# Graph network: relational messages, sparse experts, graph attention and a gated MLP

A Trainium2 kernel in Tile, and a series of changes to it. Each change is traced through the code, then its result is given.

The kernel keeps 3125 nodes in `xr` as 25 tiles of 125 rows and sorts 50000 edges by destination with two rounds of indirect scatters through DRAM, giving 416 chunks of 128 edge slots. For each chunk GpSimd gathers source rows, VectorE builds a one-hot matrix, TensorE sums the messages in PSUM, and `add_chunks` adds the result to the tile that `value_load` reads from `tile_i`. A top-2 expert block follows, then two graph-attention layers whose per-destination maximum comes from segmented scans, then an MLP with gated experts that stores `out`. Tile derives the semaphores from tile accesses; `after_all` adds the dependencies from each sorted load to all 400 scatters. Pools open and close block by block, so their sizes set what SBUF and PSUM must hold at each point.

## The inputs

The reference program's inputs, by name, type and shape:

~~~text
x: float32 [3125, 256]
src: int32 [50000]
dst: int32 [50000]
edge_type_16: int32 [50000]
edge_weight1: float32 [50000, 1]
L0_gnn_weight: float32 [16, 256, 256]
L0_ffn_gate_w: float32 [256, 16]
L0_ffn_gate_b: float32 [16]
L0_ffn_w1: float32 [16, 256, 512]
L0_ffn_w2: float32 [16, 256, 512]
L0_ffn_w3: float32 [16, 512, 256]
L1_gnn_W1: float32 [256, 256]
L1_gnn_a_src1: float32 [8, 32]
L1_gnn_a_dst1: float32 [8, 32]
L1_gnn_b1: float32 [256]
L1_gnn_W2: float32 [256, 256]
L1_gnn_a_src2: float32 [8, 32]
L1_gnn_a_dst2: float32 [8, 32]
L1_gnn_b2: float32 [256]
L1_ffn_sW1: float32 [256, 256]
L1_ffn_sb1: float32 [256]
L1_ffn_sW2: float32 [256, 128]
L1_ffn_sb2: float32 [128]
L1_ffn_sW3: float32 [128, 256]
L1_ffn_sb3: float32 [256]
L1_ffn_eW1: float32 [4, 256, 128]
L1_ffn_eb1: float32 [4, 128]
L1_ffn_eW2: float32 [4, 128, 64]
L1_ffn_eb2: float32 [4, 64]
L1_ffn_eW3: float32 [4, 64, 256]
L1_ffn_eb3: float32 [4, 256]
L1_ffn_gW: float32 [256, 4]
L1_ffn_gb: float32 [4]
~~~

## The kernel

This version passes the check below.

~~~python
from contextlib import ExitStack
import concourse.bass as bass
import concourse.tile as tile
from concourse import mybir
from concourse._compat import with_exitstack
F32 = mybir.dt.float32
BF16 = mybir.dt.bfloat16
I32 = mybir.dt.int32
AF = mybir.ActivationFunctionType
OP = mybir.AluOpType
AX = mybir.AxisListType
PSUM = bass.MemoryType.PSUM
DRAM = bass.MemoryType.DRAM
N = 3125
T = 25
R = 125
D = 256
E = 50000
J = E // R
RELS = 16
H = 8
HD = 32
NC = 416
NG = 4
CG = NC // NG
VB = 5
NEG = -1.0e38
EPS = 1e-5
@with_exitstack
def gnn_kernel(ctx: ExitStack, tc: tile.TileContext, a: dict, out: bass.AP):
    nc = tc.nc
    const = ctx.enter_context(tc.tile_pool(name="const", bufs=1))
    keep = ctx.enter_context(tc.tile_pool(name="keep", bufs=1))
    dram = ctx.enter_context(tc.tile_pool(name="dram", bufs=1, space=DRAM))
    iota_i = const.tile([128, 128], I32, name="iota_i")
    nc.gpsimd.iota(iota_i, pattern=[[1, 128]], base=0, channel_multiplier=-1)
    ident = const.tile([128, 128], F32, name="ident")
    nc.vector.tensor_scalar(ident, iota_i, 0.0, None, op0=OP.is_equal)
    before = const.tile([128, 128], F32, name="before")
    nc.vector.tensor_scalar(before, iota_i, 0.0, None, op0=OP.is_gt)
    iota_r = const.tile([128, 128], F32, name="iota_r")
    nc.gpsimd.iota(iota_r, pattern=[[1, 128]], base=0, channel_multiplier=0,
                   allow_small_or_imprecise_dtypes=True)
    iota_c = const.tile([128, NC], F32, name="iota_c")
    nc.gpsimd.iota(iota_c, pattern=[[1, NC]], base=0, channel_multiplier=0,
                   allow_small_or_imprecise_dtypes=True)
    iota_p = const.tile([128, 1], F32, name="iota_p")
    nc.gpsimd.iota(iota_p, pattern=[[0, 1]], base=0, channel_multiplier=1,
                   allow_small_or_imprecise_dtypes=True)
    ones = const.tile([128, 128], F32, name="ones")
    nc.vector.memset(ones, 1.0)
    x_nodes = a["x"].rearrange("(t d) f -> d t f", d=R)
    out_nodes = out.rearrange("(t d) f -> d t f", d=R)
    xr = keep.tile([R, T, D], F32, name="xr")
    for t in range(0, T, 5):
        nc.sync.dma_start(xr[:, t:t + 5, :], x_nodes[:, t:t + 5, :])
    def transpose_nodes(src, xT, psum, t0, nt):
        for k in range(2):
            p = psum.tile([128, 4 * R], F32, name="ptr", bufs=2)
            for t in range(nt):
                nc.tensor.transpose(p[:, t * R:(t + 1) * R], src[:, t, k * 128:(k + 1) * 128],
                                    ident[:R, :R])
            nc.scalar.copy(xT[:, k, t0 * R:(t0 + nt) * R], p[:, :nt * R])
    def layernorm_T(pool, psum, xT):
        for t0 in range(0, T, 4):
            nt = min(4, T - t0)
            x = xr[:, t0:t0 + nt, :]
            st = pool.tile([R, 4, 4], F32, name="ln_st", bufs=2)
            xc = pool.tile([R, 4, D], F32, name="ln_xc", bufs=2)
            sq = pool.tile([R, D], F32, name="ln_sq", bufs=2)
            nc.vector.tensor_reduce(st[:, :nt, 0:1], x, AX.X, OP.add)
            nc.vector.tensor_scalar(st[:, :nt, 1:2], st[:, :nt, 0:1], 1.0 / D, None, op0=OP.mult)
            nc.vector.tensor_sub(xc[:, :nt, :], x, st[:, :nt, 1:2].to_broadcast([R, nt, D]))
            for t in range(nt):
                nc.scalar.activation(sq, xc[:, t, :], AF.Square, accum_out=st[:, t, 2:3])
            nc.vector.tensor_scalar(st[:, :nt, 2:3], st[:, :nt, 2:3], 1.0 / D, EPS, op0=OP.mult, op1=OP.add)
            nc.scalar.activation(st[:, :nt, 3:4], st[:, :nt, 2:3], AF.Sqrt)
            nc.vector.reciprocal(st[:, :nt, 3:4], st[:, :nt, 3:4])
            nc.vector.tensor_mul(xc[:, :nt, :], xc[:, :nt, :], st[:, :nt, 3:4].to_broadcast([R, nt, D]))
            transpose_nodes(xc, xT, psum, t0, nt)
    src_i = keep.tile([128, NC], I32, name="src_i")
    rg_i = keep.tile([128, NC], I32, name="rg_i")
    lo_f = keep.tile([128, NC], F32, name="lo_f")
    w_f = keep.tile([128, NC], F32, name="w_f")
    tile_i = keep.tile([1, NC], I32, name="tile_i")
    tile_oh = keep.tile([T, NC], F32, name="tile_oh")
    lo_rows = dram.tile([NC, 128], F32, name="lo_rows")
    def gather(dst, table, idx):
        return nc.gpsimd.indirect_dma_start(
            out=dst, out_offset=None, in_=table,
            in_offset=bass.IndirectOffsetOnAxis(ap=idx, axis=0))
    def scatter_all(table, idx, rec, key):
        made = []
        for j in range(J):
            s = nc.gpsimd.indirect_dma_start(
                out=table, out_offset=bass.IndirectOffsetOnAxis(ap=idx[:, j:j + 1], axis=0),
                in_=rec[:, j, :], in_offset=None)
            if j:
                tc.declare_no_dep(s.ins, group=key, reason="distinct rows")
            tc.add_to_no_dep_group(key, s.ins)
            made.append(s.ins)
        return made
    def after_all(load, scatters):
        for s in scatters:
            tc.add_manual_dep(load.ins, s.name,
                              mybir.DependencyInfo(mybir.DependencyClass.Sync, mybir.DependencyReason.DATA),
                              reason="every scattered row")
    def add_chunks(message, acc):
        with tc.manual_schedule(engines={mybir.EngineType.DVE}):
            ahead = [message(c) for c in range(2)]
            for c in range(NC):
                if c + 2 < NC:
                    ahead.append(message(c + 2))
                t = nc.vector.value_load(tile_i[0:1, c:c + 1], min_val=0, max_val=T - 1)
                dst = acc[:, bass.ds(t, 1), :]
                nc.vector.tensor_add(dst, dst, ahead.pop(0)[:, None, :])
    def positions(pool, psum, key, nb, padded):
        counts = pool.tile([R, nb], F32, name=f"counts{nb}")
        for v0 in range(0, nb, VB):
            m = pool.tile([R, VB, J], BF16, name="m", bufs=2)
            for v in range(VB):
                nc.vector.tensor_scalar(m[:, v, :], key, float(v0 + v), None, op0=OP.is_equal)
            nc.vector.tensor_reduce(counts[:, v0:v0 + VB], m, AX.X, OP.add)
        p_tot = psum.tile([128, nb], F32, name="p_tot")
        nc.tensor.matmul(p_tot, ones[:R, :], counts, start=True, stop=True)
        p_bef = psum.tile([R, nb], F32, name="p_bef")
        nc.tensor.matmul(p_bef, before[:R, :R], counts, start=True, stop=True)
        tot = pool.tile([128, nb], F32, name=f"tot{nb}")
        nc.vector.tensor_copy(tot, p_tot)
        unit = 1.0
        if padded:
            ti = pool.tile([128, nb], I32, name="ti")
            nc.vector.tensor_scalar(ti, tot, 127.0, None, op0=OP.add)
            nc.vector.tensor_scalar(ti, ti, 7, None, op0=OP.arith_shift_right)
            nc.vector.tensor_copy(tot, ti)
            unit = 128.0
        first = pool.tile([128, nb], F32, name=f"first{nb}")
        nc.vector.tensor_tensor_scan(first, ones[:, :nb], tot, 0.0, OP.mult, OP.add)
        nc.vector.tensor_sub(first, first, tot)
        base = pool.tile([R, nb], F32, name=f"base{nb}")
        nc.vector.scalar_tensor_tensor(base, first[:R, :], unit, p_bef, op0=OP.mult, op1=OP.add)
        nc.vector.tensor_scalar(base, base, -1.0, None, op0=OP.add)
        pos = pool.tile([R, J], F32, name="pos", bufs=2)
        nc.vector.memset(pos, 0.0)
        for v0 in range(0, nb, VB):
            m = pool.tile([R, VB, J], BF16, name="m", bufs=2)
            for v in range(VB):
                nc.vector.tensor_scalar(m[:, v, :], key, float(v0 + v), None, op0=OP.is_equal)
            run = pool.tile([R, VB, J], F32, name="run", bufs=2)
            nc.vector.tensor_tensor_scan(run.rearrange("p v j -> p (v j)"), flags,
                                         m.rearrange("p v j -> p (v j)"), 0.0, OP.mult, OP.add)
            for v in range(VB):
                nc.vector.scalar_tensor_tensor(run[:, v, :], run[:, v, :], base[:, v0 + v:v0 + v + 1],
                                               m[:, v, :], op0=OP.add, op1=OP.mult)
            part = pool.tile([R, J], F32, name="part", bufs=2)
            nc.vector.tensor_reduce(part, run.rearrange("p v j -> p j v"), AX.X, OP.add)
            nc.vector.tensor_add(pos, pos, part)
        return pos, first
    def tile_of(pool, dst):
        qi = pool.tile([R, J], I32, name="qi", bufs=2)
        nc.vector.tensor_scalar(qi, dst, 4195.0, None, op0=OP.mult)
        nc.vector.tensor_scalar(qi, qi, 19, None, op0=OP.arith_shift_right)
        hi = pool.tile([R, J], F32, name="hi", bufs=2)
        nc.vector.tensor_copy(hi, qi)
        lo = pool.tile([R, J], F32, name="lo", bufs=2)
        nc.vector.scalar_tensor_tensor(lo, hi, -float(R), dst, op0=OP.mult, op1=OP.add)
        return hi, lo
    with ExitStack() as st:
        xTp = st.enter_context(tc.tile_pool(name="xT1", bufs=1))
        wk = st.enter_context(tc.tile_pool(name="wk1", bufs=1))
        sort = st.enter_context(ExitStack())
        srt = sort.enter_context(tc.tile_pool(name="srt", bufs=1))
        e_int = srt.tile([R, 3, J], I32, name="e_int")
        for k, name in enumerate(("src", "edge_type_16", "dst")):
            nc.sync.dma_start(e_int[:, k, :], a[name].rearrange("(p j) -> p j", p=R))
        e_w = srt.tile([R, J], F32, name="e_w")
        nc.sync.dma_start(e_w, a["edge_weight1"].rearrange("(p j) o -> p (j o)", p=R))
        w_rel = wk.tile([128, 2, RELS, D], F32, name="w_rel")
        for k in range(2):
            nc.sync.dma_start(w_rel[:, k], a["L0_gnn_weight"][:, k * 128:(k + 1) * 128, :]
                              .rearrange("r p o -> p r o"))
        rows1 = dram.tile([E, 4], F32, name="rows1")
        rows2 = dram.tile([128 * NC, 4], F32, name="rows2")
        table = dram.tile([N * RELS, D], F32, name="table")
        ps_t = st.enter_context(tc.tile_pool(name="ps_t", bufs=2, space=PSUM))
        xT = xTp.tile([128, 2, N], F32, name="xT")
        with tc.tile_pool(name="ln1", bufs=1) as ln:
            layernorm_T(ln, ps_t, xT)
        ps_s = st.enter_context(tc.tile_pool(name="ps_s", bufs=1, space=PSUM))
        flags = srt.tile([R, VB * J], BF16, name="flags")
        nc.vector.memset(flags, 1.0)
        nc.vector.memset(flags.rearrange("p (v j) -> p v j", v=VB)[:, :, 0:1], 0.0)
        blank = srt.tile([128, NC, 4], F32, name="blank", tag="slots")
        nc.gpsimd.memset(blank, 0.0)
        nc.gpsimd.memset(blank[:, :, 3:4], -1.0)
        nc.scalar.dma_start(rows2.rearrange("(q c) k -> q (c k)", q=128),
                            blank.rearrange("q c k -> q (c k)"))
        rec = srt.tile([R, J, 4], F32, name="rec", tag="edges")
        nc.vector.tensor_copy(rec[:, :, 0], e_int[:, 0, :])
        nc.vector.tensor_copy(rec[:, :, 1], e_int[:, 1, :])
        nc.vector.tensor_copy(rec[:, :, 2], e_w)
        nc.vector.tensor_copy(rec[:, :, 3], e_int[:, 2, :])
        _, lo = tile_of(srt, rec[:, :, 3])
        pos, _ = positions(srt, ps_s, lo, R, False)
        idx1 = srt.tile([R, J], I32, name="idx1")
        nc.vector.tensor_copy(idx1, pos)
        scattered = scatter_all(rows1, idx1, rec, "sort1")
        rec2 = srt.tile([R, J, 4], F32, name="rec2", tag="edges")
        load = nc.sync.dma_start(rec2.rearrange("p j k -> p (j k)"),
                                 rows1.rearrange("(p j) k -> p (j k)", p=R))
        after_all(load, scattered)
        hi, _ = tile_of(srt, rec2[:, :, 3])
        pos, first = positions(srt, ps_s, hi, T, True)
        pos_i = srt.tile([R, J], I32, name="pos_i")
        nc.vector.tensor_copy(pos_i, pos)
        c_i = srt.tile([R, J], I32, name="c_i")
        nc.vector.tensor_scalar(c_i, pos_i, 7, None, op0=OP.arith_shift_right)
        nc.vector.tensor_scalar(pos_i, pos_i, 127, None, op0=OP.bitwise_and)
        idx2 = srt.tile([R, J], I32, name="idx2")
        nc.vector.scalar_tensor_tensor(idx2, pos_i, float(NC), c_i, op0=OP.mult, op1=OP.add)
        scattered = scatter_all(rows2, idx2, rec2, "sort2")
        rec3 = srt.tile([128, NC, 4], F32, name="rec3", tag="slots")
        load = nc.sync.dma_start(rec3.rearrange("q c k -> q (c k)"),
                                 rows2.rearrange("(q c) k -> q (c k)", q=128))
        after_all(load, scattered)
        table_v = table.rearrange("(t d r) f -> t d (r f)", d=R, r=RELS)
        for t in range(T):
            for half in range(2):
                tr = wk.tile([R, RELS // 2 * D], F32, name="tr", bufs=2)
                for q in range(RELS // 4):
                    r0 = half * (RELS // 2) + 2 * q
                    p = ps_t.tile([R, 2 * D], F32, name="p_tr", bufs=3)
                    for k in range(2):
                        nc.tensor.matmul(p, xT[:, k, t * R:(t + 1) * R],
                                         w_rel[:, k, r0:r0 + 2, :].rearrange("p r o -> p (r o)"),
                                         start=(k == 0), stop=(k == 1))
                    nc.scalar.copy(tr[:, 2 * q * D:(2 * q + 2) * D], p)
                nc.sync.dma_start(table_v[t, :, half * (RELS // 2) * D:(half + 1) * (RELS // 2) * D], tr)
        tile_f = wk.tile([128, NC], F32, name="tile_f")
        nc.vector.memset(tile_f, 0.0)
        for t in range(1, T):
            nc.vector.scalar_tensor_tensor(tile_f, iota_c, first[:, t:t + 1], tile_f,
                                           op0=OP.is_ge, op1=OP.add)
        nc.vector.tensor_copy(tile_i, tile_f[0:1, :])
        nc.vector.tensor_scalar(tile_oh, tile_f[:T, :], iota_p[:T, :], None, op0=OP.is_equal)
        nc.vector.tensor_copy(src_i, rec3[:, :, 0])
        nc.vector.scalar_tensor_tensor(rg_i, rec3[:, :, 0], float(RELS), rec3[:, :, 1],
                                       op0=OP.mult, op1=OP.add)
        nc.vector.tensor_copy(w_f, rec3[:, :, 2])
        dst_f = keep.tile([128, NC], F32, name="dst_f")
        nc.vector.tensor_copy(dst_f, rec3[:, :, 3])
        nc.vector.scalar_tensor_tensor(lo_f, tile_f, -float(R), dst_f, op0=OP.mult, op1=OP.add)
        sort.close()
        def message(c):
            g = wk.tile([128, D], F32, name="g", bufs=8)
            gather(g, table, rg_i[:, c:c + 1])
            oh = wk.tile([128, R], F32, name="oh", bufs=4)
            nc.vector.tensor_scalar(oh, iota_r[:, :R], lo_f[:, c:c + 1], w_f[:, c:c + 1],
                                    op0=OP.is_equal, op1=OP.mult)
            p = ps_t.tile([R, D], F32, name="p_tr", bufs=3)
            nc.tensor.matmul(p, oh, g, start=True, stop=True)
            return p
        add_chunks(message, xr)
    keep2 = ctx.enter_context(tc.tile_pool(name="keep2", bufs=1))
    cut_f = keep2.tile([CG, NG * H * 128], BF16, name="cut_f")
    cut_b = keep2.tile([CG, NG * H * 128], BF16, name="cut_b")
    not_first = keep2.tile([CG, NG, 128], F32, name="not_first")
    not_last = keep2.tile([CG, NG, 128], F32, name="not_last")
    carry = keep2.tile([H, 4, NC], F32, name="carry")
    with ExitStack() as st:
        srt = st.enter_context(tc.tile_pool(name="chg", bufs=1))
        ps_t = st.enter_context(tc.tile_pool(name="ps_chg", bufs=2, space=PSUM))
        dst_c = srt.tile([CG, NG, 128], F32, name="dst_c")
        lo_c = srt.tile([CG, NG, 128], F32, name="lo_c")
        for s, d in ((dst_f, dst_c), (lo_f, lo_c)):
            p = ps_t.tile([128, NG, 128], F32, name="ptr", bufs=2)
            for g in range(NG):
                nc.tensor.transpose(p[:CG, g, :], s[:, g * CG:(g + 1) * CG], ident)
            nc.scalar.copy(d, p[:CG])
        nc.sync.dma_start(lo_rows.rearrange("(g c) q -> c g q", c=CG), lo_c)
        step = srt.tile([CG, NG, 128], F32, name="step")
        nc.vector.memset(step, NEG)
        nc.vector.tensor_tensor(step[:, :, 1:], dst_c[:, :, 1:], dst_c[:, :, :127], OP.not_equal)
        nc.vector.tensor_scalar(step[:, :, 1:], step[:, :, 1:], NEG, None, op0=OP.mult)
        cf = cut_f.rearrange("c (g h q) -> c g h q", g=NG, h=H)
        cb = cut_b.rearrange("c (g h q) -> c g h q", g=NG, h=H)
        nc.vector.memset(cut_b, NEG)
        for g in range(NG):
            nc.vector.tensor_copy(cf[:, g], step[:, g:g + 1, :].to_broadcast([CG, H, 128]))
            nc.vector.tensor_copy(cb[:, g, :, :127], step[:, g:g + 1, 1:].to_broadcast([CG, H, 127]))
            nc.vector.tensor_scalar(not_first[:, g, :], dst_c[:, g, :], dst_c[:, g, 0:1], NEG,
                                    op0=OP.not_equal, op1=OP.mult)
            nc.vector.tensor_scalar(not_last[:, g, :], dst_c[:, g, :], dst_c[:, g, 127:128], NEG,
                                    op0=OP.not_equal, op1=OP.mult)
        ends = []
        for q in (0, 127):
            pick = srt.tile([128, H], F32, name=f"pick{q}")
            nc.vector.tensor_scalar(pick, iota_p.to_broadcast([128, H]), float(q), None, op0=OP.is_equal)
            p = ps_t.tile([H, NC], F32, name="ptr", bufs=2)
            nc.tensor.matmul(p, pick, dst_f, start=True, stop=True)
            e = srt.tile([H, NC], F32, name=f"end{q}")
            nc.vector.tensor_copy(e, p)
            ends.append(e)
        one = srt.tile([H, NC], F32, name="one_dst")
        nc.vector.tensor_tensor(one, ends[0], ends[1], OP.is_equal)
        joins = srt.tile([H, NC + 1], F32, name="joins")
        nc.vector.memset(joins, 0.0)
        nc.vector.tensor_tensor(joins[:, 1:NC], ends[0][:, 1:], ends[1][:, :NC - 1], OP.is_equal)
        for k, j in ((0, joins[:, :NC]), (2, joins[:, 1:])):
            nc.vector.tensor_mul(carry[:, k, :], j, one)
            nc.vector.tensor_scalar(carry[:, k, :], carry[:, k, :], -NEG, NEG, op0=OP.mult, op1=OP.add)
            nc.vector.tensor_scalar(carry[:, k + 1, :], j, -NEG, NEG, op0=OP.mult, op1=OP.add)
    def top2(pool, p, n, rev):
        hot, val = [], []
        q = p
        for k in range(2):
            v = pool.tile([R, T, 1], F32, name=f"top_v{k}")
            nc.vector.tensor_reduce(v, q, AX.X, OP.max)
            o = pool.tile([R, T, n], F32, name=f"top_o{k}")
            nc.vector.tensor_tensor(o, q, v.to_broadcast([R, T, n]), OP.is_equal)
            nc.vector.tensor_mul(o, o, rev[:, None, :].to_broadcast([R, T, n]))
            b = pool.tile([R, T, 1], F32, name=f"top_b{k}")
            nc.vector.tensor_reduce(b, o, AX.X, OP.max)
            nc.vector.tensor_tensor(o, o, b.to_broadcast([R, T, n]), OP.is_equal)
            hot.append(o)
            val.append(v)
            if k == 0:
                q = pool.tile([R, T, n], F32, name="top_rest")
                nc.vector.scalar_tensor_tensor(q, o, -4.0, p, op0=OP.mult, op1=OP.add)
        return hot, val
    def gate_exp(pool, psum, xT, w, b, n):
        gw = pool.tile([128, 2, n], F32, name="gw")
        nc.sync.dma_start(gw, w.rearrange("(k p) e -> p k e", p=128))
        gb = pool.tile([1, n], F32, name="gb")
        nc.sync.dma_start(gb, b.rearrange("(o e) -> o e", o=1))
        p = psum.tile([R, T, n], F32, name="p_gate", bufs=1)
        for t in range(T):
            for k in range(2):
                nc.tensor.matmul(p[:, t, :], xT[:, k, t * R:(t + 1) * R], gw[:, k, :],
                                 start=(k == 0), stop=False)
            nc.tensor.matmul(p[:, t, :], ones[0:1, :R], gb, start=False, stop=True)
        m = pool.tile([R, T, 1], F32, name="gm")
        nc.vector.tensor_reduce(m, p, AX.X, OP.max)
        e = pool.tile([R, T, n], F32, name="ge")
        nc.vector.tensor_tensor(e, p, m.to_broadcast([R, T, n]), OP.subtract)
        nc.scalar.activation(e, e, AF.Exp)
        rev = pool.tile([R, n], F32, name="rev")
        nc.vector.tensor_scalar(rev, iota_r[:R, :n], -1.0, float(n), op0=OP.mult, op1=OP.add)
        return e, rev
    groups = [(0, 4), (4, 4), (8, 4), (12, 4), (16, 3), (19, 3), (22, 3)]
    with ExitStack() as st:
        pool = st.enter_context(tc.tile_pool(name="moe", bufs=1))
        n_e, hid = a["L0_ffn_w1"].shape[0], a["L0_ffn_w1"].shape[2]
        nh = hid // 128
        def load_expert(e):
            w12 = pool.tile([128, 2, 2, hid], F32, name="w12", bufs=3)
            for k, name in enumerate(("L0_ffn_w1", "L0_ffn_w2")):
                nc.sync.dma_start(w12[:, k], a[name][e].rearrange("(k p) h -> p k h", p=128))
            w3 = pool.tile([128, nh, D], F32, name="w3", bufs=3)
            nc.sync.dma_start(w3, a["L0_ffn_w3"][e].rearrange("(k p) o -> p k o", p=128))
            return w12, w3
        loaded = {e: load_expert(e) for e in range(2)}
        xT = pool.tile([128, 2, N], F32, name="xT")
        with tc.tile_pool(name="ps_ln", bufs=1, space=PSUM) as ps_ln:
            layernorm_T(pool, ps_ln, xT)
            e, rev = gate_exp(pool, ps_ln, xT, a["L0_ffn_gate_w"], a["L0_ffn_gate_b"], n_e)
        hot, val = top2(pool, e, n_e, rev)
        disp = pool.tile([R, T, n_e], F32, name="disp")
        nc.vector.tensor_mul(disp, hot[0], val[0].to_broadcast([R, T, n_e]))
        nc.vector.tensor_mul(hot[1], hot[1], val[1].to_broadcast([R, T, n_e]))
        nc.vector.tensor_add(disp, disp, hot[1])
        nc.vector.tensor_add(val[0], val[0], val[1])
        nc.vector.reciprocal(val[0], val[0])
        nc.vector.tensor_mul(disp, disp, val[0].to_broadcast([R, T, n_e]))
        psum = st.enter_context(tc.tile_pool(name="ps_moe", bufs=2, space=PSUM))
        for e in range(n_e):
            w12, w3 = loaded.pop(e)
            if e + 2 < n_e:
                loaded[e + 2] = load_expert(e + 2)
            for t0, nt in groups:
                n = nt * R
                hT = pool.tile([128, nh, 4 * R], F32, name="hT", bufs=2)
                for m in range(nh):
                    ph = []
                    for which in range(2):
                        p = psum.tile([128, 4 * R], F32, name=f"ph{which}", bufs=2)
                        for k in range(2):
                            nc.tensor.matmul(p[:, :n], w12[:, which, k, m * 128:(m + 1) * 128],
                                             xT[:, k, t0 * R:t0 * R + n], start=(k == 0), stop=(k == 1))
                        ph.append(p)
                    s = pool.tile([128, 4 * R], F32, name="silu", bufs=2)
                    nc.scalar.activation(s[:, :n], ph[0][:, :n], AF.Silu)
                    nc.vector.tensor_mul(hT[:, m, :n], s[:, :n], ph[1][:, :n])
                for t in range(nt):
                    p = psum.tile([R, D], F32, name="po", bufs=2)
                    for m in range(nh):
                        nc.tensor.matmul(p, hT[:, m, t * R:(t + 1) * R], w3[:, m, :],
                                         start=(m == 0), stop=(m == nh - 1))
                    nc.vector.scalar_tensor_tensor(xr[:, t0 + t, :], p, disp[:, t0 + t, e:e + 1],
                                                   xr[:, t0 + t, :], op0=OP.mult, op1=OP.add)
    def attention(pool, xT, w_name, s_name, d_name, l, finish):
        h_tab = dram.tile([N, D], F32, name=f"h_tab{l}")
        s_tab = dram.tile([N, H], F32, name=f"s_tab{l}")
        z = pool.tile([128, NC, H], F32, name="z")
        zm = pool.tile([128, NC, H], F32, name="zm")
        ad_e = pool.tile([128, NC, H], F32, name="ad_e")
        with ExitStack() as sub:
            sb = sub.enter_context(tc.tile_pool(name=f"at{l}", bufs=1))
            ps = sub.enter_context(tc.tile_pool(name=f"ps_at{l}", bufs=2, space=PSUM))
            wx = sb.tile([128, 2, D + 2 * H], F32, name="wx")
            nc.sync.dma_start(wx[:, :, :D], a[w_name].rearrange("(k p) o -> p k o", p=128))
            av = sb.tile([128, 2, 2], F32, name="av")
            for k, name in enumerate((s_name, d_name)):
                nc.sync.dma_start(av[:, :, k], a[name].rearrange("h c -> (h c)")
                                  .rearrange("(m p) -> p m", p=128),
                                  allow_slow_non_contiguous=True)
            head = sb.tile([128, 2, H], F32, name="head")
            for m in range(2):
                off = sb.tile([128, H], F32, name="off", bufs=2)
                nc.vector.tensor_scalar(off, iota_r[:, :H], -float(HD), iota_p, op0=OP.mult, op1=OP.add)
                nc.vector.tensor_scalar(off, off, 128.0 * m, None, op0=OP.add)
                up = sb.tile([128, H], F32, name="up", bufs=2)
                nc.vector.tensor_scalar(up, off, 0.0, None, op0=OP.is_ge)
                nc.vector.tensor_scalar(off, off, float(HD), None, op0=OP.is_lt)
                nc.vector.tensor_mul(head[:, m, :], off, up)
            ab = sb.tile([128, 2, 2, H], F32, name="ab")
            for m in range(2):
                for k in range(2):
                    nc.vector.tensor_scalar(ab[:, m, k, :], head[:, m, :], av[:, m, k:k + 1], None,
                                            op0=OP.mult)
            for k in range(2):
                wT = sb.tile([128, 2, 128], F32, name="wT", bufs=2)
                p = ps.tile([128, 2, 128], F32, name="pa")
                for m in range(2):
                    nc.tensor.transpose(p[:, m, :], wx[:, k, m * 128:(m + 1) * 128], ident)
                nc.scalar.copy(wT, p)
                p = ps.tile([128, 2 * H], F32, name="pa")
                for m in range(2):
                    nc.tensor.matmul(p, wT[:, m, :], ab[:, m].rearrange("p k h -> p (k h)"),
                                     start=(m == 0), stop=(m == 1))
                nc.scalar.copy(wx[:, k, D:], p)
            sd = sb.tile([R, T, 2, H], F32, name="sd")
            h_nodes = h_tab.rearrange("(t d) f -> d t f", d=R)
            for t0 in range(0, T, 5):
                hs = sb.tile([R, 5, D], F32, name="hs", bufs=2)
                for t in range(t0, t0 + 5):
                    p = ps.tile([R, D + 2 * H], F32, name="pa")
                    for k in range(2):
                        nc.tensor.matmul(p, xT[:, k, t * R:(t + 1) * R], wx[:, k, :],
                                         start=(k == 0), stop=(k == 1))
                    nc.scalar.copy(hs[:, t - t0, :], p[:, :D])
                    nc.vector.tensor_copy(sd[:, t], p[:, D:].rearrange("p (k h) -> p k h", k=2))
                nc.sync.dma_start(h_nodes[:, t0:t0 + 5, :], hs)
            s_src = sb.tile([R, T, H], F32, name="s_src")
            nc.vector.tensor_copy(s_src, sd[:, :, 0, :])
            nc.sync.dma_start(s_tab.rearrange("(t d) h -> d t h", d=R), s_src)
            for c in range(NC):
                gather(z[:, c, :], s_tab, src_i[:, c:c + 1])
            adT = sb.tile([T, H, R], F32, name="adT")
            for h0 in range(0, H, 4):
                p = ps.tile([T, 4, R], F32, name="pa")
                for h in range(4):
                    nc.tensor.transpose(p[:, h, :], sd[:, :, 1, h0 + h], ident[:R, :R])
                nc.scalar.copy(adT[:, h0:h0 + 4, :], p)
            adc = sb.tile([R, NC, H], F32, name="adc")
            for h in range(H):
                p = ps.tile([R, NC], F32, name="pa")
                nc.tensor.matmul(p, adT[:, h, :], tile_oh, start=True, stop=True)
                nc.scalar.copy(adc[:, :, h], p)
            CB = 16
            for c0 in range(0, NC, 4 * CB):
                cn = min(4 * CB, NC - c0)
                p = ps.tile([128, 4 * CB, H], F32, name="pa")
                for b0 in range(0, cn, CB):
                    rows = sb.tile([R, CB, 128], F32, name="rows", bufs=2)
                    nc.sync.dma_start(
                        rows.rearrange("p c q -> p (c q)"),
                        bass.AP(tensor=lo_rows.tensor, offset=lo_rows.offset + (c0 + b0) * 128,
                                ap=[[0, R], [1, CB * 128]]))
                    ohT = sb.tile([R, CB, 128], F32, name="ohT", bufs=2)
                    nc.vector.tensor_scalar(ohT, rows, iota_p[:R, :], None, op0=OP.is_equal)
                    for c in range(CB):
                        nc.tensor.matmul(p[:, b0 + c, :], ohT[:, c, :], adc[:, c0 + b0 + c, :],
                                         start=True, stop=True)
                nc.scalar.copy(ad_e[:, c0:c0 + cn, :], p[:, :cn, :])
        with ExitStack() as sub:
            sb = sub.enter_context(tc.tile_pool(name=f"mx{l}", bufs=1))
            ps = sub.enter_context(tc.tile_pool(name=f"ps_mx{l}", bufs=2, space=PSUM))
            fw = sb.tile([CG, NG * H * 128], F32, name="fw")
            bw = sb.tile([CG, NG * H * 128], F32, name="bw")
            fv = fw.rearrange("c (g h q) -> c g h q", g=NG, h=H)
            bv = bw.rearrange("c (g h q) -> c g h q", g=NG, h=H)
            for g in range(NG):
                for h0 in range(0, H, 4):
                    p = ps.tile([128, 4, 128], F32, name="pm")
                    for h in range(4):
                        nc.tensor.transpose(p[:CG, h, :], z[:, g * CG:(g + 1) * CG, h0 + h], ident)
                    nc.scalar.copy(bv[:, g, h0:h0 + 4, :], p[:CG])
            nc.vector.tensor_tensor_scan(fw, cut_f, bw, NEG, OP.add, OP.max)
            nc.vector.tensor_tensor_scan(bw[:, ::-1], cut_b[:, ::-1], bw[:, ::-1], NEG, OP.add, OP.max)
            ins = []
            for k, (v, q) in enumerate(((fv, 127), (bv, 0))):
                p = ps.tile([H, NC], F32, name="pm")
                for g in range(NG):
                    nc.tensor.transpose(p[:, g * CG:(g + 1) * CG], v[:, g, :, q], ident[:CG, :CG])
                run = sb.tile([H, NC], F32, name="run", bufs=2)
                nc.vector.tensor_copy(run, p)
                cin = sb.tile([H, NC], F32, name="cin", bufs=2)
                nc.vector.memset(cin, NEG)
                if k == 0:
                    nc.vector.tensor_tensor_scan(run, carry[:, 0, :], run, NEG, OP.add, OP.max)
                    nc.vector.tensor_add(cin[:, 1:], run[:, :NC - 1], carry[:, 1, 1:])
                else:
                    nc.vector.tensor_tensor_scan(run[:, ::-1], carry[:, 2, ::-1], run[:, ::-1], NEG,
                                                 OP.add, OP.max)
                    nc.vector.tensor_add(cin[:, :NC - 1], run[:, 1:], carry[:, 3, :NC - 1])
                p = ps.tile([128, NG, H], F32, name="pm")
                for g in range(NG):
                    nc.tensor.transpose(p[:CG, g, :], cin[:, g * CG:(g + 1) * CG], ident[:H, :H])
                ci = sb.tile([CG, NG, H], F32, name="ci", bufs=2)
                nc.vector.tensor_copy(ci, p[:CG])
                ins.append(ci)
            nc.vector.tensor_max(fw, fw, bw)
            for g in range(NG):
                for h in range(H):
                    for ci, mask in zip(ins, (not_first, not_last)):
                        nc.vector.scalar_tensor_tensor(fv[:, g, h, :], mask[:, g, :], ci[:, g, h:h + 1],
                                                       fv[:, g, h, :], op0=OP.add, op1=OP.max)
                for h0 in range(0, H, 4):
                    p = ps.tile([128, 4, CG], F32, name="pm")
                    for h in range(4):
                        nc.tensor.transpose(p[:, h, :], fv[:, g, h0 + h, :], ident[:CG, :CG])
                    nc.scalar.copy(zm[:, g * CG:(g + 1) * CG, h0:h0 + 4], p.rearrange("q h c -> q c h"))
        for s in (zm, z):
            nc.vector.tensor_add(s, s, ad_e)
            nc.vector.scalar_tensor_tensor(s, s, 0.2, s, op0=OP.mult, op1=OP.max)
        nc.vector.tensor_sub(z, z, zm)
        nc.scalar.activation(z, z, AF.Exp)
        with ExitStack() as sub:
            sb = sub.enter_context(tc.tile_pool(name=f"sum{l}", bufs=1))
            ps = sub.enter_context(tc.tile_pool(name=f"ps_sum{l}", bufs=3, space=PSUM))
            acc = sb.tile([R, T, D + H], F32, name="acc")
            nc.vector.memset(acc, 0.0)
            def message(c):
                g = sb.tile([128, D], F32, name="g", bufs=12)
                gather(g, h_tab, src_i[:, c:c + 1])
                m = sb.tile([128, D + H], F32, name="m", bufs=4)
                nc.scalar.copy(m[:, D:], z[:, c, :])
                nc.vector.tensor_mul(m[:, :D].rearrange("p (h c) -> p h c", h=H),
                                     g.rearrange("p (h c) -> p h c", h=H),
                                     z[:, c, :, None].to_broadcast([128, H, HD]))
                oh = sb.tile([128, R], F32, name="oh", bufs=4)
                nc.vector.tensor_scalar(oh, iota_r[:, :R], lo_f[:, c:c + 1], None, op0=OP.is_equal)
                p = ps.tile([R, D + H], F32, name="p_sum")
                nc.tensor.matmul(p, oh, m, start=True, stop=True)
                return p
            add_chunks(message, acc)
            finish(sb, acc)
    def normalized(sb, acc, b_name, t0, nt):
        v = acc[:, t0:t0 + nt, :D]
        rd = sb.tile([R, 5, H], F32, name="rd", bufs=2)
        nc.vector.tensor_scalar(rd[:, :nt], acc[:, t0:t0 + nt, D:], 1e-16, None, op0=OP.add)
        nc.vector.reciprocal(rd[:, :nt], rd[:, :nt])
        for t in range(nt):
            vt = acc[:, t0 + t, :D].rearrange("p (h c) -> p h c", h=H)
            nc.vector.tensor_mul(vt, vt, rd[:, t, :, None].to_broadcast([R, H, HD]))
        nc.vector.tensor_add(v, v, bias_rows[b_name][:, None, :].to_broadcast([R, nt, D]))
        return v
    with ExitStack() as st:
        pool = st.enter_context(tc.tile_pool(name="gat", bufs=1))
        bias_rows = {}
        for name in ("L1_gnn_b1", "L1_gnn_b2"):
            b = pool.tile([R, D], F32, name=f"row_{name}")
            nc.sync.dma_start(b, bass.AP(tensor=a[name].tensor, offset=a[name].offset,
                                         ap=[[0, R], [1, D]]))
            bias_rows[name] = b
        xT = pool.tile([128, 2, N], F32, name="xT")
        with tc.tile_pool(name="ln3", bufs=1) as ln, tc.tile_pool(name="ps_ln3", bufs=1, space=PSUM) as ps:
            layernorm_T(ln, ps, xT)
        def elu(sb, acc):
            with tc.tile_pool(name="ps_elu", bufs=1, space=PSUM) as ps:
                for t0 in range(0, T, 4):
                    nt = min(4, T - t0)
                    v = normalized(sb, acc, "L1_gnn_b1", t0, nt)
                    en = sb.tile([R, 4, D], F32, name="en", bufs=2)
                    nc.vector.tensor_scalar(en[:, :nt], v, 0.0, None, op0=OP.min)
                    nc.scalar.activation(en[:, :nt], en[:, :nt], AF.Exp)
                    nc.vector.tensor_scalar(en[:, :nt], en[:, :nt], -1.0, None, op0=OP.add)
                    nc.vector.scalar_tensor_tensor(en[:, :nt], v, 0.0, en[:, :nt], op0=OP.max, op1=OP.add)
                    transpose_nodes(en, xT, ps, t0, nt)
        def residual(sb, acc):
            for t0 in range(0, T, 5):
                v = normalized(sb, acc, "L1_gnn_b2", t0, 5)
                nc.vector.tensor_add(xr[:, t0:t0 + 5, :], xr[:, t0:t0 + 5, :], v)
        attention(pool, xT, "L1_gnn_W1", "L1_gnn_a_src1", "L1_gnn_a_dst1", 1, elu)
        attention(pool, xT, "L1_gnn_W2", "L1_gnn_a_src2", "L1_gnn_a_dst2", 2, residual)
    with ExitStack() as st:
        pool = st.enter_context(tc.tile_pool(name="mlp", bufs=1))
        n_e = a["L1_ffn_eW1"].shape[0]
        def column(name, ap, n, m):
            b = pool.tile([n, m], F32, name=name)
            nc.sync.dma_start(b, ap.rearrange("(m p) -> p m", p=n), allow_slow_non_contiguous=True)
            return b
        s1 = pool.tile([128, 2, 256], F32, name="s1")
        nc.sync.dma_start(s1, a["L1_ffn_sW1"].rearrange("(k p) h -> p k h", p=128))
        s2 = pool.tile([128, 2, 128], F32, name="s2")
        nc.sync.dma_start(s2, a["L1_ffn_sW2"].rearrange("(k p) h -> p k h", p=128))
        s3 = pool.tile([128, D], F32, name="s3")
        nc.sync.dma_start(s3, a["L1_ffn_sW3"])
        sb3 = pool.tile([1, D], F32, name="sb3")
        nc.sync.dma_start(sb3, a["L1_ffn_sb3"].rearrange("(o h) -> o h", o=1))
        e1 = pool.tile([128, n_e, 2, 128], F32, name="e1")
        e2 = pool.tile([128, n_e, 64], F32, name="e2")
        e3 = pool.tile([65, n_e, D], F32, name="e3")
        for e in range(n_e):
            nc.sync.dma_start(e1[:, e], a["L1_ffn_eW1"][e].rearrange("(k p) h -> p k h", p=128))
        nc.sync.dma_start(e2, a["L1_ffn_eW2"].rearrange("e p h -> p e h"))
        nc.sync.dma_start(e3[:64], a["L1_ffn_eW3"].rearrange("e p h -> p e h"))
        nc.sync.dma_start(e3[64:65], a["L1_ffn_eb3"].rearrange("(o e) h -> o e h", o=1))
        b1 = column("b1", a["L1_ffn_sb1"], 128, 2)
        b2 = column("b2", a["L1_ffn_sb2"], 128, 1)
        eb1 = column("eb1", a["L1_ffn_eb1"].rearrange("e h -> (e h)"), 128, n_e)
        eb2 = column("eb2", a["L1_ffn_eb2"].rearrange("e h -> (e h)"), 64, n_e)
        xT = pool.tile([128, 2, N], F32, name="xT")
        with tc.tile_pool(name="ps_ln4", bufs=1, space=PSUM) as ps:
            layernorm_T(pool, ps, xT)
            gates, rev = gate_exp(pool, ps, xT, a["L1_ffn_gW"], a["L1_ffn_gb"], n_e)
        tot = pool.tile([R, T, 1], F32, name="tot")
        nc.vector.tensor_reduce(tot, gates, AX.X, OP.add)
        nc.vector.reciprocal(tot, tot)
        nc.vector.tensor_mul(gates, gates, tot.to_broadcast([R, T, n_e]))
        hot, val = top2(pool, gates, n_e, rev)
        nc.vector.tensor_sub(val[1], val[1], val[0])
        nc.scalar.activation(val[1], val[1], AF.Exp)
        nc.vector.tensor_scalar(val[0], val[1], 1.0, None, op0=OP.add)
        nc.vector.reciprocal(val[0], val[0])
        wt = pool.tile([R, T, n_e], F32, name="wt")
        nc.vector.tensor_mul(wt, hot[1], val[1].to_broadcast([R, T, n_e]))
        nc.vector.tensor_add(wt, wt, hot[0])
        nc.vector.tensor_mul(wt, wt, val[0].to_broadcast([R, T, n_e]))
        psum = st.enter_context(tc.tile_pool(name="ps_mlp", bufs=2, space=PSUM))
        def layer(dst, parts, bias, rows):
            p = psum.tile([128, 4 * R], F32, name="ph", bufs=3)
            n = parts[0][1].shape[-1]
            for i, (w, x) in enumerate(parts):
                nc.tensor.matmul(p[:rows, :n], w, x, start=(i == 0), stop=(i == len(parts) - 1))
            nc.scalar.activation(dst, p[:rows, :n], AF.Relu, bias=bias)
        for t0, nt in groups:
            n = nt * R
            xs = [xT[:, k, t0 * R:t0 * R + n] for k in range(2)]
            h1 = pool.tile([128, 2, 4 * R], F32, name="h1", bufs=2)
            h2 = pool.tile([128, 4 * R], F32, name="h2", bufs=2)
            for m in range(2):
                layer(h1[:, m, :n], [(s1[:, k, m * 128:(m + 1) * 128], xs[k]) for k in range(2)],
                      b1[:, m:m + 1], 128)
            layer(h2[:, :n], [(s2[:, k, :], h1[:, k, :n]) for k in range(2)], b2, 128)
            g2 = []
            for e in range(n_e):
                g1 = pool.tile([128, 4 * R], F32, name="g1", bufs=2)
                layer(g1[:, :n], [(e1[:, e, k, :], xs[k]) for k in range(2)], eb1[:, e:e + 1], 128)
                g = pool.tile([65, 4 * R], F32, name=f"g2_{e}", bufs=2)
                nc.vector.memset(g[64:65, :], 1.0)
                layer(g[:64, :n], [(e2[:, e, :], g1[:, :n])], eb2[:, e:e + 1], 64)
                g2.append(g)
            for t in range(nt):
                x = xr[:, t0 + t, :]
                cols = slice(t * R, (t + 1) * R)
                p = psum.tile([R, D], F32, name="po", bufs=3)
                nc.tensor.matmul(p, h2[:, cols], s3, start=True, stop=False)
                nc.tensor.matmul(p, ones[0:1, :R], sb3, start=False, stop=True)
                nc.vector.tensor_add(x, x, p)
                for e in range(n_e):
                    p = psum.tile([R, D], F32, name="po", bufs=3)
                    nc.tensor.matmul(p, g2[e][:, cols], e3[:, e, :], start=True, stop=True)
                    nc.vector.scalar_tensor_tensor(x, p, wt[:, t0 + t, e:e + 1], x,
                                                   op0=OP.mult, op1=OP.add)
            nc.sync.dma_start(out_nodes[:, t0:t0 + nt, :], xr[:, t0:t0 + nt, :])
_INS = [
    "x", "src", "dst", "edge_type_16", "edge_weight1", "L0_gnn_weight", "L0_ffn_gate_w", "L0_ffn_gate_b",
    "L0_ffn_w1", "L0_ffn_w2", "L0_ffn_w3", "L1_gnn_W1", "L1_gnn_a_src1", "L1_gnn_a_dst1", "L1_gnn_b1",
    "L1_gnn_W2", "L1_gnn_a_src2", "L1_gnn_a_dst2", "L1_gnn_b2", "L1_ffn_sW1", "L1_ffn_sb1", "L1_ffn_sW2",
    "L1_ffn_sb2", "L1_ffn_sW3", "L1_ffn_sb3", "L1_ffn_eW1", "L1_ffn_eb1", "L1_ffn_eW2", "L1_ffn_eb2",
    "L1_ffn_eW3", "L1_ffn_eb3", "L1_ffn_gW", "L1_ffn_gb",
]
def kernel(**inputs):
    import numpy as np
    import concourse.bacc as bacc
    from concourse.bass_utils import run_bass_kernel_spmd
    nc = bacc.Bacc("TRN2", target_bir_lowering=False, num_devices=1)
    arrays, aps = {}, {}
    for name in _INS:
        x = np.ascontiguousarray(inputs[name])
        arrays[f"in_{name}"] = x
        aps[name] = nc.dram_tensor(f"in_{name}", x.shape, mybir.dt.from_np(x.dtype), kind="ExternalInput").ap()
    out = nc.dram_tensor("out", (N, D), F32, kind="ExternalOutput").ap()
    with tile.TileContext(nc) as tc:
        gnn_kernel(tc, aps, out)
    r = run_bass_kernel_spmd(nc, [arrays], core_ids=[0])
    return r.results[0]["out"]
~~~

## The check

Each version is built for the chip and then run in the instruction-level simulator with its race detector on. The run must end, and the outputs must be finite and agree with the reference within bounds. A version can fail by a data race (a PSUM bank conflict among them), a semaphore race, a deadlock, NaN or inf, wrong values, a read of memory that it has not written, or a refusal by the build. The simulator fills memory that was never written with NaN and refuses most reads of bytes that still belong to an earlier tile. Tile gives a tile its slot at its first write; tiles of one tag take their slots in the order in which the code first writes them, while other ready work may be reordered; a deadlock over slots is found when the kernel is built.

## Change 1, to the kernel above

~~~diff
--- before.py
+++ after.py
@@ -205,7 +205,7 @@
         idx1 = srt.tile([R, J], I32, name="idx1")
         nc.vector.tensor_copy(idx1, pos)
         scattered = scatter_all(rows1, idx1, rec, "sort1")
-        rec2 = srt.tile([R, J, 4], F32, name="rec2", tag="edges")
+        rec2 = srt.tile([R, J, 4], F32, name="rec2")
         load = nc.sync.dma_start(rec2.rearrange("p j k -> p (j k)"),
                                  rows1.rearrange("(p j) k -> p (j k)", p=R))
         after_all(load, scattered)
@@ -219,7 +219,7 @@
         idx2 = srt.tile([R, J], I32, name="idx2")
         nc.vector.scalar_tensor_tensor(idx2, pos_i, float(NC), c_i, op0=OP.mult, op1=OP.add)
         scattered = scatter_all(rows2, idx2, rec2, "sort2")
-        rec3 = srt.tile([128, NC, 4], F32, name="rec3", tag="slots")
+        rec3 = srt.tile([128, NC, 4], F32, name="rec3")
         load = nc.sync.dma_start(rec3.rearrange("q c k -> q (c k)"),
                                  rows2.rearrange("(q c) k -> q (c k)", q=128))
         after_all(load, scattered)
~~~

The change drops the shared tags "edges" and "slots" from rec2 and rec3, so each takes a slot under its own name beside rec and blank in srt. Two things are to be checked: whether every tile of srt fits in SBUF beside the other pools open at that time, and whether the loads into rec2 and rec3 still come after all the scatters into rows1 and rows2.

A pool takes the sum of its tags, each times its `bufs`, with rows rounded up to 32 B. Open below `srt` are `const` with 4,256 B per partition, `keep` with 37,248 (`xr` 25,600 and seven `NC`-wide tiles of 1,664), `xT1` with 25,024 and `wk1` with 61,056, of which `w_rel` is 32,768. That is 127,584 B.

With the tags "edges" and "slots" shared, `srt` sums to 72,544 B. Under their own names `rec2` adds 400 × 4 × 4 = 6,400 B and `rec3` adds 416 × 4 × 4 = 6,656 B, which makes 85,600 B. The total is 213,184 B. The Trainium skill's page "SBUF — State Buffer" leaves 224 − 16 = 208 KiB, or 212,992 B, so `srt` does not fit, even before `ln1` asks for 10,368 B more while `srt` is open.

Both `after_all(load, scattered)` lines stand unchanged, and each gives its load a Sync dependency on all J = 400 scatters, so the order of the loads holds. The build refuses the pool `srt`.

Verdict: the build refuses it.

Result: the version was refused by the build.

~~~text
ValueError: Not enough space for pool "srt" with 83.59375 kb per partition, max_allocated=0 in MemoryType.SB. There was 83.25 kb per partition left
  Pool allocated at kernel.py:172
  line 697, in kernel: gnn_kernel(tc, aps, out)
~~~

## Change 2, to the kernel above

~~~diff
--- before.py
+++ after.py
@@ -84,6 +84,11 @@
     w_f = keep.tile([128, NC], F32, name="w_f")
     tile_i = keep.tile([1, NC], I32, name="tile_i")
     tile_oh = keep.tile([T, NC], F32, name="tile_oh")
+    cut_f = keep.tile([CG, NG * H * 128], BF16, name="cut_f")
+    cut_b = keep.tile([CG, NG * H * 128], BF16, name="cut_b")
+    not_first = keep.tile([CG, NG, 128], F32, name="not_first")
+    not_last = keep.tile([CG, NG, 128], F32, name="not_last")
+    carry = keep.tile([H, 4, NC], F32, name="carry")
     lo_rows = dram.tile([NC, 128], F32, name="lo_rows")
     def gather(dst, table, idx):
         return nc.gpsimd.indirect_dma_start(
~~~

The change adds tile() calls in keep for cut_f, cut_b, not_first, not_last and carry, while the later calls in keep2 that bind the same names stay. Two things are to be checked: whether SBUF holds whatever the added keep tiles occupy during the sort and table phase, and whether every later write and read of these five names reaches one and the same set of tiles.

The five added calls name new tags in `keep`: `cut_f` and `cut_b` at 4 × 8 × 128 × 2 = 8,192 B each, `not_first` and `not_last` at 2,048 B each, and `carry` at 4 × 416 × 4 = 6,656 B. A pool reserves room for every tag its tile() calls name; the first write only hands out a slot inside that room. `keep` therefore grows by 27,136 B, from 37,248 to 64,384 B per partition, and stays open for the whole kernel.

Under `srt` then lie `const` 4,256, `keep` 64,384, `xT1` 25,024 and `wk1` 61,056 B, together 154,720 B. Of 208 KiB, 212,992 B, that leaves at most 58,272 B. The tags of `srt` sum to 72,544 B, with the two `run` buffers alone at 16,000, so `srt` has no room.

The names are consistent: the `keep2` calls rebind all five before `nc.vector.memset(cut_b, NEG)` and every other access, so all writes and reads reach the `keep2` tiles. The `keep` ones are dead weight, and the build refuses `srt`.

Verdict: the build refuses it.

Result: the version was refused by the build.

~~~text
ValueError: Not enough space for pool "srt" with 70.84375 kb per partition, max_allocated=0 in MemoryType.SB. There was 56.75 kb per partition left
  Pool allocated at kernel.py:177
  line 702, in kernel: gnn_kernel(tc, aps, out)
~~~

## Change 3, to the kernel above

~~~diff
--- before.py
+++ after.py
@@ -314,18 +314,18 @@
         hot, val = [], []
         q = p
         for k in range(2):
-            v = pool.tile([R, T, 1], F32, name=f"top_v{k}")
+            v = pool.tile([R, T, 1], F32, name=f"v{k}")
             nc.vector.tensor_reduce(v, q, AX.X, OP.max)
-            o = pool.tile([R, T, n], F32, name=f"top_o{k}")
+            o = pool.tile([R, T, n], F32, name=f"o{k}")
             nc.vector.tensor_tensor(o, q, v.to_broadcast([R, T, n]), OP.is_equal)
             nc.vector.tensor_mul(o, o, rev[:, None, :].to_broadcast([R, T, n]))
-            b = pool.tile([R, T, 1], F32, name=f"top_b{k}")
+            b = pool.tile([R, T, 1], F32, name=f"b{k}")
             nc.vector.tensor_reduce(b, o, AX.X, OP.max)
             nc.vector.tensor_tensor(o, o, b.to_broadcast([R, T, n]), OP.is_equal)
             hot.append(o)
             val.append(v)
             if k == 0:
-                q = pool.tile([R, T, n], F32, name="top_rest")
+                q = pool.tile([R, T, n], F32, name="rest")
                 nc.vector.scalar_tensor_tensor(q, o, -4.0, p, op0=OP.mult, op1=OP.add)
         return hot, val
     def gate_exp(pool, psum, xT, w, b, n):
@@ -350,6 +350,7 @@
     groups = [(0, 4), (4, 4), (8, 4), (12, 4), (16, 3), (19, 3), (22, 3)]
     with ExitStack() as st:
         pool = st.enter_context(tc.tile_pool(name="moe", bufs=1))
+        psum = st.enter_context(tc.tile_pool(name="ps_moe", bufs=2, space=PSUM))
         n_e, hid = a["L0_ffn_w1"].shape[0], a["L0_ffn_w1"].shape[2]
         nh = hid // 128
         def load_expert(e):
~~~

The change shortens the names of the tiles in top2 and opens a pool ps_moe at the start of the expert block, keeping the later line that opens ps_moe. Two things are to be checked: whether PSUM has banks for both ps_moe pools beside ps_ln, and whether each new name in top2 gets a slot no other live tile needs in the pools moe and mlp.

The name `psum` is bound to the early `ps_moe` and rebound by the later line before any `psum.tile`. The early pool has no tile and takes no bank. `ps_ln` closes before the second `ps_moe` opens with `ph0`, `ph1` and `po`, two banks each, six of eight. PSUM holds.

In `moe` the new names are unique. In `mlp`, `column("b1", ...)` already makes a tile `b1` with bufs=1. Its DMA comes first in the code, so it holds the slot until the seventh group's `layer(h1[:, m, :n], ...)` has read it. In `top2` at k = 1, `nc.vector.tensor_reduce(b, o, AX.X, OP.max)` writes another `b1` and waits.

Without it `hot[1]` and `wt` stay unfinished, so no `scalar_tensor_tensor` reads an expert's `po`. Three such tiles fill the three `po` slots inside the first group, and the `h2` of groups one and two hold both slots with reads still to come. In group three the `h2` activation waits and keeps its `ph`, and so do the activations into `g2_0` and `g2_1`, whose two slots each are held by groups one and two in the same way; the three `ph` slots fill, the seventh group's `h1` never runs, and `b1` is never released. The circle closes.

Verdict: it deadlocks.

Result: the version deadlocked.

~~~text
DeadlockException: Deadlock detected!
Tile g2_0_41841 (needed by I-41842, InstMemset from kernel.py::663) is waiting for a slot of tag 'g2_0' (without tag= or offset=, a tile's tag is its name) of pool 'mlp' (bufs=2); all of that tag's slots are held by g2_0_41603, g2_0_41722.
Tile g2_1_41851 (needed by I-41852, InstMemset from kernel.py::663) is waiting for a slot of tag 'g2_1' (without tag= or offset=, a tile's tag is its name) of pool 'mlp' (bufs=2); all of that tag's slots are held by g2_1_41613, g2_1_41732.
Tile g2_2_41861 (needed by I-41862, InstMemset from kernel.py::663) is waiting for a slot of tag 'g2_2' (without tag= or offset=, a tile's tag is its name) of pool 'mlp' (bufs=2); all of that tag's slots are held by g2_2_41623, g2_2_41742.
[cut]
~~~

## Change 4, to the kernel above

This one passes the check and is taken as given; later changes start from it.

~~~diff
--- before.py
+++ after.py
@@ -89,8 +89,8 @@
         return nc.gpsimd.indirect_dma_start(
             out=dst, out_offset=None, in_=table,
             in_offset=bass.IndirectOffsetOnAxis(ap=idx, axis=0))
-    def scatter_all(table, idx, rec, key):
-        made = []
+    def scatter_all(table, idx, rec, key, fill=None):
+        last = []
         for j in range(J):
             s = nc.gpsimd.indirect_dma_start(
                 out=table, out_offset=bass.IndirectOffsetOnAxis(ap=idx[:, j:j + 1], axis=0),
@@ -98,8 +98,8 @@
             if j:
                 tc.declare_no_dep(s.ins, group=key, reason="distinct rows")
             tc.add_to_no_dep_group(key, s.ins)
-            made.append(s.ins)
-        return made
+            last.append(s.ins)
+        return last
     def after_all(load, scatters):
         for s in scatters:
             tc.add_manual_dep(load.ins, s.name,
~~~

## Change 5, on top of change 4

~~~diff
--- before.py
+++ after.py
@@ -547,14 +547,15 @@
                 m = sb.tile([128, D + H], F32, name="m", bufs=4)
                 nc.scalar.copy(m[:, D:], z[:, c, :])
                 nc.vector.tensor_mul(m[:, :D].rearrange("p (h c) -> p h c", h=H),
-                                     g.rearrange("p (h c) -> p h c", h=H),
+                                     g[:, :D].rearrange("p (h c) -> p h c", h=H),
                                      z[:, c, :, None].to_broadcast([128, H, HD]))
                 oh = sb.tile([128, R], F32, name="oh", bufs=4)
                 nc.vector.tensor_scalar(oh, iota_r[:, :R], lo_f[:, c:c + 1], None, op0=OP.is_equal)
                 p = ps.tile([R, D + H], F32, name="p_sum")
                 nc.tensor.matmul(p, oh, m, start=True, stop=True)
-                return p
-            add_chunks(message, acc)
+                t = nc.vector.value_load(tile_i[0:1, c:c + 1], min_val=0, max_val=T - 1)
+                dst = acc[:, bass.ds(t, 1), :]
+                nc.vector.tensor_add(dst, dst, p[:, None, :])
             finish(sb, acc)
     def normalized(sb, acc, b_name, t0, nt):
         v = acc[:, t0:t0 + nt, :D]
@@ -596,6 +597,7 @@
         attention(pool, xT, "L1_gnn_W2", "L1_gnn_a_src2", "L1_gnn_a_dst2", 2, residual)
     with ExitStack() as st:
         pool = st.enter_context(tc.tile_pool(name="mlp", bufs=1))
+        psum = st.enter_context(tc.tile_pool(name="ps_mlp", bufs=2, space=PSUM))
         n_e = a["L1_ffn_eW1"].shape[0]
         def column(name, ap, n, m):
             b = pool.tile([n, m], F32, name=name)
@@ -638,7 +640,6 @@
         nc.vector.tensor_mul(wt, hot[1], val[1].to_broadcast([R, T, n_e]))
         nc.vector.tensor_add(wt, wt, hot[0])
         nc.vector.tensor_mul(wt, wt, val[0].to_broadcast([R, T, n_e]))
-        psum = st.enter_context(tc.tile_pool(name="ps_mlp", bufs=2, space=PSUM))
         def layer(dst, parts, bias, rows):
             p = psum.tile([128, 4 * R], F32, name="ph", bufs=3)
             n = parts[0][1].shape[-1]
~~~

The change moves the value_load and the addition into acc into attention's message, removes its return and the add_chunks call, slices g explicitly, and opens ps_mlp at the start of the mlp block. Two things are to be checked: whether message's body is traced for every chunk before finish reads acc, and whether the banks of ps_mlp and ps_ln4 fit in PSUM together.

In `attention`, `def message(c):` now holds the `value_load` and the addition into `acc`, and the line that called it, `add_chunks(message, acc)`, is gone. No line of `attention` calls `message`, so its body is traced for none of the 416 chunks. `finish(sb, acc)` reads the zeros of `nc.vector.memset(acc, 0.0)`, and the attention sums are missing. These zeros are written, finite data; the omission acts only when the program runs.

The MLP block is met earlier, in the build. `ps_mlp` is entered on `st` at the top, so it is open through `with tc.tile_pool(name="ps_ln4", bufs=1, space=PSUM) as ps:`. It has `ph` with bufs=3 at 4 × 125 × 4 = 2,000 B and `po` with bufs=3 at 1,024 B, each padded to a bank: six banks.

`ps_ln4` needs two banks for `ptr` and at least one for `p_gate`. The Trainium skill's page "PSUM — Partial Sum Buffer" gives eight banks per partition. Six taken leave two, three are asked for, and the build refuses `ps_ln4`.

Verdict: the build refuses it.

Result: the version was refused by the build.

~~~text
ValueError: Not enough space for pool "ps_ln4" with 6 kb per partition, max_allocated=0 in MemoryType.PSUM. There was 2 banks left
  Pool allocated at kernel.py:627
  line 698, in kernel: gnn_kernel(tc, aps, out)
~~~
